# A change to a kernel

A Trainium2 kernel in raw Bass. Each change is traced through the code before it is run; then its result is given, and at the end why.

## The inputs

From the reference program:

~~~python
kernel_name = 'mk_flamingo_gated_d2_seqx_r4_679b9d'
~~~

The reference program's inputs, by name, type and shape:

~~~text
x: float32 [4, 1024, 256]
ctx_768: float32 [4, 77, 192]
g_xattn: float32 [2]
g_ffn: float32 [2]
L0_xattn_Wq: float32 [256, 256]
L0_xattn_bq: float32 [256]
L0_xattn_Wk: float32 [192, 256]
L0_xattn_bk: float32 [256]
L0_xattn_Wv: float32 [192, 256]
L0_xattn_bv: float32 [256]
L0_xattn_Wo: float32 [256, 256]
L0_xattn_bo: float32 [256]
L0_ffn_Wg: float32 [256, 8]
L0_ffn_W1: float32 [8, 256, 1024]
L0_ffn_b1: float32 [8, 1024]
L0_ffn_W2: float32 [8, 1024, 256]
L0_ffn_b2: float32 [8, 256]
L1_xattn_w_q: float32 [256, 1024]
L1_xattn_w_kv: float32 [192, 2048]
L1_xattn_w_out: float32 [1024, 256]
L1_xattn_b_out: float32 [256]
L1_ffn_W_in: float32 [256, 1024]
L1_ffn_b_in: float32 [1024]
L1_ffn_W_out: float32 [1024, 256]
L1_ffn_b_out: float32 [256]
~~~

## The kernel

This version passes the check below. Parts that the changes do not touch are left out, as marked.

~~~python
import itertools
from contextlib import ExitStack
import concourse.bass as bass
from concourse import mybir
F32 = mybir.dt.float32
BF16 = mybir.dt.bfloat16
I32 = mybir.dt.int32
I16 = mybir.dt.int16
U32 = mybir.dt.uint32
ALU = mybir.AluOpType
ACT = mybir.ActivationFunctionType
AX = mybir.AxisListType.X
RMAX = bass.bass_isa.ReduceOp.max
P = 128
B, N, D = 4, 1024, 256
KEYS, DC = 77, 192
TILES = B * N // P
# ... lines 18 to 20 left out
ROWS = HEADS * KEYS
RCH = -(-ROWS // P)
# ... lines 23 to 37 left out
MAGIC = 1.5 * 2.0 ** 23
def wait(eng, sem, value):
    if isinstance(value, int) and value <= 0:
        return
    eng.wait_ge(sem, value)
# ... lines 43 to 58 left out
def blocks_of(hpg):
    out = []
    for g in range(HEADS // hpg):
        lo, hi = g * hpg * KEYS, (g + 1) * hpg * KEYS
        out += [(c, g) for c in range(RCH) if c * P < hi and (c + 1) * P > lo]
# ... lines 64 to 72 left out
def prologue(nc, io, C, ctx_rows):
    with ExitStack() as ctx:
        m = Mem(nc, ctx, C.sems, "pro")
        ps = m.ps("ps", [P, 2, 512])
        loaded, ones_set, ident_set, turned, copied = (m.sem(x) for x in ("loaded", "ones", "ident", "turned", "copied"))
        ones_row = m.sem("ones_row")
        C.ctx_copied, C.ones_row = copied, ones_row
# ... lines 80 to 84 left out
        def _(pool):
            pool.memset(C.ident[:, :], 0.0).then_inc(ones_set, 1)
# ... lines 87 to 89 left out
            pool.affine_select(out=C.ident[:, :], in_=C.ident[:, :], compare_op=ALU.not_equal, fill=1.0, base=0,
# ... lines 91 to 93 left out
        def _(pe):
            pe.wait_ge(loaded, 16)
            pe.wait_ge(ident_set, 1)
            for b in range(B):
                if b >= 2:
                    pe.wait_ge(copied, 2 * (b - 1))
                for k, (at, n) in enumerate(CTX_K):
                    pe.transpose(ps[0:n, b % 2, k * KEYS:(k + 1) * KEYS], ctx_rows[:, b, at:at + n],
                                 C.ident[0:KEYS, 0:KEYS]).then_inc(turned, 1)
# ... lines 103 to 109 left out
def attention(nc, C, x_in, x_out, w, gate_col, split, v_dram, ahead, w_next, g_in):
# ... lines 111 to 116 left out
    first_of = [c * P // PAIR for c in range(RCH)]
    blocks = [(c, q, i) for c in range(RCH) for i, q in enumerate((first_of[c], first_of[c] + 1))
# ... lines 119 to 123 left out
    RING, SKEW, NZ = 8, 3, 3
    with ExitStack() as ctx:
# ... lines 126 to 134 left out
        v_flat = split["w1s"][:, E * KD - 2, :, :].rearrange("p c f -> p (c f)").bitcast(F32)[:, 0:B * RCH * dh].rearrange(
            "p (b c d) -> p b c d", b=B, c=RCH)
# ... lines 137 to 139 left out
        vmask = m.sb("vmask", [P, RCH, HEADS])
        kblk = m.sb("kblk", [P, 2, ng, PAIR])
        vmask4 = m.sb("vmask4", [P, RCH, 4])
        vblk = m.sb("vblk", [P, 2, RCH, 2, 32])
# ... lines 144 to 154 left out
        z = m.sb("z", [P, NZ, ROWS])
        ssum = m.sb("ssum", [P, HEADS])
        rsum = m.sb("rsum", [P, 2, HEADS])
        pT = m.sb("pT", [P, RCH, P])
# ... lines 159 to 163 left out
        ps_p = m.ps("ps_p", [P, 2, 512])
        scores = ps_sc[:, :, 0:BANK].rearrange("p j (x k) -> p j x k", k=KEYS)
        ps_vo = m.ps("ps_vo", [P, 512])
        ps_x, ps_q = ps_xq[:, 0:D], ps_xq[:, D:2 * D]
        ps_v, ps_o = ps_vo[:, 0:D], ps_vo[:, D:2 * D]
        keys_in, weights_in, gbo_done = m.sem("keys_in"), m.sem("weights_in"), m.sem("gbo_done")
        queries_in = m.sem("queries_in")
        gates_in, tanh_done = m.sem("gates_in"), m.sem("tanh_done")
        v_out = [m.sem(f"v_out{i}") for i in range(B // 2)]
        v_in = [m.sem(f"v_in{i}") for i in range(B // 2)]
        x_loaded = [m.sem(f"x_loaded{i}") for i in range(RING)]
        x_stored = [m.sem(f"x_stored{i}") for i in range(2)]
        ahead_in = m.sem("ahead_in")
        piece_in = [m.sem(f"piece_in{i}") for i in range(2)]
        names = ("stats_done", "mean_done", "veps_done", "rstd_done", "shift_done", "xn_done", "turned_x", "xnT_done", "q_done",
                 "qT_done", "k_proj", "kT_done", "k_done", "v_proj", "v_rows_done", "v_done", "scores_done", "max_done", "mx_done", "z_done",
                 "zc_done", "exp_done", "sum_done", "rsum_done", "norm_done", "turned_p", "pT_done", "pv_done",
                 "attn_done", "o_done", "xo_done", "xb_done", "mask_step", "kmask_done", "limit_set", "hi_done", "lo_done")
        s = {n: m.sem(n) for n in names}
        N_WEIGHTS = 8
        block = C.block
        def run(eng, slot):
            for T in range(TILES + SKEW):
                slot(T, T % TPB, T // TPB)
        def has(T):
            return 0 <= T < TILES
        def load_projection(eng, dst, name, bias, sem):
            for k, (at, n) in enumerate(CTX_K):
                eng.dma_start(dst[0:n, k, :], w[name][at:at + n, :]).then_inc(sem, 16)
            eng.dma_start(dst[DC - P:DC - P + 1, 1, :], w[bias].unsqueeze(0)).then_inc(sem, 16)
        @block.sync
        def _(sp):
            def load(T, r):
                sp.dma_start(x[:, r, :], x_in[T * P:(T + 1) * P, :]).then_inc(x_loaded[r], 16)
            def load_ahead():
                for i in range(2):
                    sp.wait_ge(x_stored[i], 16 * AHEAD_ROWS // 2)
                sp.dma_start(ahead["x"][:, :, :], x_out[0:AHEAD_ROWS * P, :].rearrange("(t p) d -> p t d", p=P)).then_inc(ahead_in, 16)
            def load_ahead_weights(g):
                cols = slice(g * P, (g + 1) * P)
                for k, (at, n) in enumerate(CTX_K):
                    sp.dma_start(ahead["wkv"][0:n, g, k, :, :],
                                 w_next["wkv"].rearrange("c (o n) -> c o n", o=2)[at:at + n, :, cols]).then_inc(ahead_in, 16)
                sp.dma_start(ahead["wq"][:, g, :, :], w_next["wq"].rearrange("(k p) n -> p k n", p=P)[:, :, cols]).then_inc(ahead_in, 16)
                sp.dma_start(ahead["wo"][:, g, :], w_next["wo"][g * P:(g + 1) * P, :]).then_inc(ahead_in, 16)
            def store_values(pair):
                sp.wait_ge(s["v_rows_done"], pair + 1)
                for b in (2 * pair, 2 * pair + 1):
                    sp.dma_start(v_dram[b].rearrange("(h k) d -> k h d", h=HEADS),
                                 v_rows[:, b, :].rearrange("k (h d) -> k h d", h=HEADS)).then_inc(v_out[pair], 16)
            def load_values(pair):
                whole = (RCH - 1) * P
                sp.wait_ge(v_out[pair], 32)
                for b in (2 * pair, 2 * pair + 1):
                    sp.dma_start(v_flat[:, b, 0:RCH - 1, :], v_dram[b, 0:whole, :].rearrange("(c p) d -> p c d", p=P)
                                 ).then_inc(v_in[pair], 16)
                    sp.dma_start(v_flat[0:ROWS - whole, b, RCH - 1, :], v_dram[b, whole:ROWS, :]).then_inc(v_in[pair], 16)
            load(0, 0)
            load_projection(sp, wk, "wk", "bk", keys_in)
            load(1, 1)
            for i in range(2):
                sp.dma_start(g_row[:, 2 * i:2 * i + 2], g_in[i].partition_broadcast(P)).then_inc(gates_in, 16)
            sp.dma_start(wo[:, :, :], w["wo"].rearrange("(g p) n -> p g n", p=P)).then_inc(weights_in, 16)
            for r in range(2, RING - SKEW):
                load(r, r)
            def slot(T, t, b):
                if has(T):
                    wait(sp, s["hi_done"], 2 * (T - 1))
                    wait(sp, s["lo_done"], 2 * (T - 1))
                    sp.dma_start(stage[:, t % 2, 0, :],
                                 split["w1"].rearrange("e (c p) f -> (e c) p f", p=P)
                                 [bass.ds(b * (TPB // 2) + t // 2, 1), :, t % 2 * 512:(t % 2 + 1) * 512]
                                 .rearrange("o p f -> p (o f)")).then_inc(piece_in[t % 2], 16)
                    sp.dma_start(stage[:, t % 2, 1, :].rearrange("p (g d) -> p g d", d=D),
                                 split["w2"].rearrange("e (g p) d -> p (e g) d", p=P)
                                 [:, bass.ds(T * 2, 2), :]).then_inc(piece_in[t % 2], 16)
                if has(T - SKEW):
                    sp.wait_ge(s["xo_done"], T - SKEW + 1)
                    sp.dma_start(x_out[(T - SKEW) * P:(T - SKEW + 1) * P, :],
                                 xo[:, (t - SKEW) % 2, :]).then_inc(x_stored[(t - SKEW) % 2], 16)
                    if has(T + RING - SKEW):
# ... lines 245 to 253 stand in the diff
                if T == 7:
                    load_values(1)
                if T == TILES - 6:
                    load_ahead()
                if T in (TILES - 5, TILES - 4):
                    load_ahead_weights(T - (TILES - 5))
            run(sp, slot)
            sp.wait_ge(ahead_in, 16 * (1 + 2 * 4))
            for i in range(2):
                sp.wait_ge(x_stored[i], 16 * TILES // 2)
        @block.gpsimd
        def _(pool):
            def power(T, u):
                pool.wait_ge(s["veps_done"], T + 1)
                wait(pool, s["xn_done"], T - 1)
                pool.tensor_tensor(rstd[:, u:u + 1], veps[:, u:u + 1], C.half[:, 0:1], ALU.pow).then_inc(s["rstd_done"], 1)
            pool.memset(kmask8[:, :], 1.0).then_inc(s["mask_step"], 1)
            pool.memset(vmask[:, :, :], 1.0).then_inc(s["mask_step"], 1)
            pool.memset(v_flat[:, :, RCH - 1, :], 0.0).then_inc(s["mask_step"], 1)
            pool.memset(vmask4[:, :, :], 0.0).then_inc(s["mask_step"], 1)
            pool.wait_ge(s["mask_step"], 4)
            pool.affine_select(out=kmask8[:, :], in_=kmask8[:, :], compare_op=ALU.is_ge, fill=0.0, base=0,
                               pattern=[[-dh, hpg]], channel_multiplier=1).then_inc(s["mask_step"], 1)
            pool.wait_ge(s["mask_step"], 5)
            pool.affine_select(out=kmask8[:, :], in_=kmask8[:, :], compare_op=ALU.is_ge, fill=0.0, base=dh - 1,
                               pattern=[[dh, hpg]], channel_multiplier=-1).then_inc(s["mask_step"], 1)
            power(0, 0)
            power(1, 1)
            pool.affine_select(out=vmask[:, :, :], in_=vmask[:, :, :], compare_op=ALU.is_ge, fill=0.0, base=0,
                               pattern=[[P, RCH], [-KEYS, HEADS]], channel_multiplier=1).then_inc(s["mask_step"], 1)
            pool.wait_ge(s["mask_step"], 7)
            pool.affine_select(out=vmask[:, :, :], in_=vmask[:, :, :], compare_op=ALU.is_ge, fill=0.0, base=KEYS - 1,
                               pattern=[[-P, RCH], [KEYS, HEADS]], channel_multiplier=-1).then_inc(s["mask_step"], 1)
            pool.wait_ge(s["mask_step"], 8)
            for c in range(RCH):
                h0 = 2 * first_of[c]
                n = min(4, HEADS - h0)
                pool.tensor_copy(vmask4[:, c, 0:n], vmask[:, c, h0:h0 + n]).then_inc(s["mask_step"], 1)
            pool.wait_ge(weights_in, 16 * N_WEIGHTS)
            pool.wait_ge(tanh_done, 1)
            pool.tensor_scalar(gbo[:, :], gbo[:, :], C.gate[:, gate_col:gate_col + 1], None,
                               ALU.mult).then_inc(gbo_done, 1)
            pool.wait_ge(gbo_done, 1)
            def slot(T, t, b):
                u = t % 2
                if has(T + 2):
                    power(T + 2, u)
                if has(T):
                    pool.wait_ge(s["xn_done"], T + 1)
                    pool.tensor_tensor(x[:, t, :], x[:, t, :], gbo[:, :], ALU.add).then_inc(s["xb_done"], 1)
                    pool.wait_ge(s["hi_done"], 2 * T + 1)
                    w1, w2 = split["w1s"], split["w2s"]
                    at, cols = T // 2, slice(u * 512, (u + 1) * 512)
                    pool.tensor_tensor(w1[:, at, 1, cols], stage[:, u, 0, :], w1[:, at, 0, cols],
                                       ALU.subtract).then_inc(s["lo_done"], 1)
                if has(T - 1):
                    v = (t - 1) % 2
                    pool.wait_ge(s["rsum_done"], T)
                    zt = z[:, (T - 1) % NZ, :].rearrange("p (h k) -> p h k", k=KEYS)
                    pool.tensor_tensor(zt, zt, rsum[:, v, :].unsqueeze(2).broadcast_to((P, HEADS, KEYS)),
                                       ALU.mult).then_inc(s["norm_done"], 1)
                if has(T):
                    pool.wait_ge(s["hi_done"], 2 * T + 2)
                    pool.tensor_tensor(w2[:, 2 * T:2 * T + 2, D:2 * D],
                                       stage[:, u, 1, :].rearrange("p (g d) -> p g d", d=D),
                                       w2[:, 2 * T:2 * T + 2, 0:D], ALU.subtract).then_inc(s["lo_done"], 1)
            run(pool, slot)
        @block.tensor
        def _(pe):
            def turn_x(T):
                pe.wait_ge(s["xn_done"], T + 1)
                wait(pe, s["qT_done"], T)
                for k in range(KD):
                    mm = pe.transpose(ps_x[:, k * P:(k + 1) * P], xn[:, k * P:(k + 1) * P], C.ident[:, :])
                mm.then_inc(s["turned_x"], 1)
# ... lines 329 to 335 stand in the diff
                    n = (b1 - b0) * KEYS
                    out = ps_p[:, 0, g * KEYS:(g + 1) * KEYS] if b1 == 1 else ps_p[:, bank + g, 0:n]
                    for k, rows in enumerate(ctx_rows):
                        mm = pe.matmul(out, wk[0:rows, k, g * P:(g + 1) * P], C.ctxT[0:rows, k, b0:b1, :],
                                       start=(k == 0), stop=(k == 1))
                mm.then_inc(s["k_proj"], 1)
            def values(pair, bank):
                for b in (2 * pair, 2 * pair + 1):
                    for k, rows in enumerate(ctx_rows):
                        mm = pe.matmul(ps_p[0:KEYS, bank, b % 2 * D:(b % 2 + 1) * D], C.ctxT[0:rows, k, b, :],
                                       wv[0:rows, k, :], start=(k == 0), stop=(k == 1))
                mm.then_inc(s["v_proj"], 1)
            pe.wait_ge(C.ctx_copied, 2 * B)
            pe.wait_ge(C.ones_row, 1)
            pe.wait_ge(keys_in, 16 * 3)
            keys(0, 1, 0)
            turn_x(0)
            pe.wait_ge(queries_in, 32)
            def slot(T, t, b):
                u = t % 2
                if has(T):
                    pe.wait_ge(s["xnT_done"], T + 1)
                    for g in range(ng):
                        for k in range(KD):
                            mm = pe.matmul(ps_q[:, g * P:(g + 1) * P], wq[:, k, g * P:(g + 1) * P], xnT[:, k, :],
                                           start=(k == 0), stop=(k == KD - 1))
                    mm.then_inc(s["q_done"], 1)
                if has(T - 3):
                    pe.wait_ge(s["attn_done"], T - 2)
                    for g in range(ng):
                        mm = pe.matmul(ps_o, attnT[:, g, :], wo[:, g, :], start=(g == 0), stop=(g == ng - 1))
                    mm.then_inc(s["o_done"], 1)
                if has(T):
                    pe.wait_ge(s["qT_done"], T + 1)
                    if t == 0:
                        pe.wait_ge(s["k_done"], b + 1)
                    wait(pe, s["z_done"], T)
                    for g in range(ng):
                        for j in range(LANES):
                            lane = slice(32 * j, 32 * j + 32)
                            mm = pe.matmul(ps_sc[:, j, g * PAIR:(g + 1) * PAIR], qT[lane, g, :], kblk[lane, b % 2, g, :],
                                           start=True, stop=True)
                    mm.then_inc(s["scores_done"], 1)
                if has(T - 2):
                    pe.wait_ge(s["norm_done"], T - 1)
# ... lines 381 to 393 stand in the diff
                        pe.wait_ge(s["v_done"], bv + 1)
                    ready = 0
                    for i in turns:
                        c, q, half = blocks[i]
                        j, g = q // ng, q % ng
                        if c // 4 >= ready:
                            pe.wait_ge(s["pT_done"], 3 * (T - 2) + c // 4 + 1)
                            ready = c // 4 + 1
                        mine = [cc for cc, qq, _ in blocks if qq == q]
                        n = min(P, ROWS - c * P)
                        mm = pe.matmul(ps_v[32 * j:32 * j + 32, g * P:(g + 1) * P], vblk[0:n, bv % 2, c, half, :], pT[0:n, c, :],
                                       start=(c == mine[0]), stop=(c == mine[-1]))
                    mm.then_inc(s["pv_done"], 1)
                if T == 0:
                    pe.wait_ge(weights_in, 16 * N_WEIGHTS)
                    values(0, 1)
                if T == 1:
                    values(1, 0)
                    pe.wait_ge(s["v_rows_done"], 2)
                    keys(1, B, 0)
            run(pe, slot)
        @block.scalar
        def _(act):
            def normal(T, u, r):
                act.wait_ge(s["shift_done"], T + 1)
                wait(act, s["turned_x"], T)
                act.activation(xn[:, :], x[:, r, :], ACT.Identity, scale=rstd[:, u:u + 1],
                               bias=shift[:, u:u + 1]).then_inc(s["xn_done"], 1)
            act.dma_start(wq[:, :, :], w["wq"].rearrange("(k p) n -> p k n", p=P)).then_inc(queries_in, 16)
            with nc.allow_non_contiguous_dma(reason="a short bias, one element to a partition"):
                act.dma_start(bq[:, :], w["bq"].rearrange("(g p) -> p g", p=P)).then_inc(queries_in, 16)
            for g in range(ng):
                for k, (at, n) in enumerate(CTX_K):
                    act.dma_start(wv[0:n, k, :].rearrange("p (j g d) -> p g j d", j=LANES, g=ng)[:, g, :, :],
                                  w["wv"][at:at + n, g * P:(g + 1) * P].rearrange("p (j d) -> p j d", j=LANES)
                                  ).then_inc(weights_in, 16)
                act.dma_start(wv[DC - P:DC - P + 1, 1, :].rearrange("p (j g d) -> p g j d", j=LANES, g=ng)[:, g, :, :],
                              w["bv"].unsqueeze(0)[:, g * P:(g + 1) * P].rearrange("p (j d) -> p j d", j=LANES)
                              ).then_inc(weights_in, 16)
            act.dma_start(gbo[:, :], w["bo"].partition_broadcast(P)).then_inc(weights_in, 16)
            def v_copy(pair):
                act.wait_ge(s["v_proj"], pair + 1)
                act.activation(v_rows[:, 2 * pair:2 * pair + 2, :].rearrange("p b d -> p (b d)"),
                               ps_p[0:KEYS, 1 - pair, :], ACT.Copy).then_inc(s["v_rows_done"], 1)
            act.wait_ge(gates_in, 32)
            act.activation(C.gate[:, :], g_row[:, :], ACT.Tanh).then_inc(tanh_done, 1)
            normal(0, 0, 0)
            act.wait_ge(queries_in, 32)
            def slot(T, t, b):
                u = t % 2
                if has(T - 3):
                    act.wait_ge(s["pv_done"], T - 2)
                    wait(act, s["o_done"], T - 3)
                    act.activation(attnT[:, :, :].rearrange("p g t -> p (g t)"), ps_v, ACT.Copy).then_inc(s["attn_done"], 1)
                if has(T + 1):
                    normal(T + 1, 1 - u, (t + 1) % RING)
                if has(T):
                    act.wait_ge(s["q_done"], T + 1)
                    wait(act, s["scores_done"], T)
                    for g in range(ng):
                        ins = act.activation(qT[:, g, :], ps_q[:, g * P:(g + 1) * P], ACT.Identity, bias=bq[:, g:g + 1])
                    ins.then_inc(s["qT_done"], 1)
                if has(T - 1):
                    zt = z[:, (T - 1) % NZ, :]
                    act.wait_ge(s["z_done"], T)
                    act.activation(zt, zt, ACT.Relu, scale=-1.0).then_inc(s["zc_done"], 1)
                    act.wait_ge(s["zc_done"], T)
                    act.activation(zt, zt, ACT.Exp, scale=-scale).then_inc(s["exp_done"], 1)
                if has(T - 2):
# ... lines 463 to 481 stand in the diff
                                   ACT.Copy).then_inc(s["hi_done"], 1)
                if T == 0:
                    v_copy(0)
                if T == 1:
                    v_copy(1)
                    act.wait_ge(s["k_proj"], 2)
                    act.activation(kT[:, :, 1:B, :].rearrange("p g b k -> p g (b k)"), ps_p[:, 0:ng, 0:(B - 1) * KEYS],
                                   ACT.Copy).then_inc(s["kT_done"], 1)
            run(act, slot)
        @block.vector
        def _(dve):
            def ln_stats(T, u, r, turn):
                dve.wait_ge(x_loaded[r], 16 * (turn + 1))
                dve.bn_stats(stats[:, u, :], x[:, r, :]).then_inc(s["stats_done"], 1)
                dve.wait_ge(s["stats_done"], T + 1)
            def ln_mean(T, u):
                dve.bn_aggr(mv[:, u, :], stats[:, u, :]).then_inc(s["mean_done"], 1)
                dve.wait_ge(s["mean_done"], T + 1)
                dve.tensor_scalar(veps[:, u:u + 1], mv[:, u, 1:2], EPS, None, ALU.add).then_inc(s["veps_done"], 1)
            def ln_shift(T, u):
                dve.wait_ge(s["rstd_done"], T + 1)
                wait(dve, s["xn_done"], T - 1)
                dve.tensor_scalar(shift[:, u:u + 1], mv[:, u, 0:1], rstd[:, u:u + 1], -1.0, ALU.mult,
                                  ALU.mult).then_inc(s["shift_done"], 1)
            def block_keys(b):
                wait(dve, s["scores_done"], TPB * (b - 1))
                if b:
                    dve.wait_ge(s["kT_done"], 1)
                    rows = kT[:, :, b, :]
                else:
                    dve.wait_ge(s["mask_step"], 6)
                    dve.tensor_reduce(kmask[:, :], kmask8[:, :].rearrange("p (j i) -> p i j", i=2), AX,
                                      ALU.add).then_inc(s["kmask_done"], 1)
                    dve.wait_ge(s["kmask_done"], 1)
                    dve.wait_ge(s["k_proj"], 1)
                    rows = ps_p[:, 0, 0:ng * KEYS].rearrange("p (g k) -> p g k", g=ng)
                dve.tensor_tensor(kblk[:, b % 2, :, :].rearrange("p g (h k) -> p g h k", k=KEYS),
                                  rows.unsqueeze(2).broadcast_to((P, ng, 2, KEYS)),
                                  kmask[:, :].unsqueeze(1).unsqueeze(3).broadcast_to((P, ng, 2, KEYS)),
                                  ALU.mult).then_inc(s["k_done"], 1)
            def block_values(b):
                dve.wait_ge(v_in[b // 2], 64)
                wait(dve, s["pv_done"], TPB * (b - 1))
                if b == 0:
                    dve.wait_ge(s["mask_step"], 8 + RCH)
                ins = dve.tensor_tensor(vblk[:, b % 2, :, :, :].rearrange("p c i (h d) -> p c (i h) d", d=dh),
                                        v_flat[:, b, :, :].unsqueeze(2).broadcast_to((P, RCH, 4, dh)),
                                        vmask4[:, :, :].unsqueeze(3).broadcast_to((P, RCH, 4, dh)), ALU.mult)
                ins.then_inc(s["v_done"], 1)
            def sums(T, v):
                dve.wait_ge(s["exp_done"], T + 1)
                dve.tensor_reduce(ssum[:, :], z[:, T % NZ, :].rearrange("p (h k) -> p h k", k=KEYS), AX,
                                  ALU.add).then_inc(s["sum_done"], 1)
                dve.wait_ge(s["sum_done"], T + 1)
                wait(dve, s["norm_done"], T - 1)
                dve.reciprocal(rsum[:, v, :], ssum[:, :]).then_inc(s["rsum_done"], 1)
            def turned(T):
                dve.wait_ge(s["turned_x"], T + 1)
                wait(dve, s["q_done"], T)
                dve.tensor_copy(xnT[:, :, :].rearrange("p k t -> p (k t)"), ps_x).then_inc(s["xnT_done"], 1)
            ln_stats(0, 0, 0, 0)
            ln_mean(0, 0)
            ln_shift(0, 0)
            ln_stats(1, 1, 1, 0)
            ln_mean(1, 1)
            block_keys(0)
            turned(0)
            ln_shift(1, 1)
            dve.wait_ge(tanh_done, 1)
            dve.memset(limit[:, :], CLAMP / scale).then_inc(s["limit_set"], 1)
            dve.wait_ge(s["limit_set"], 1)
            def slot(T, t, b):
                u = t % 2
                if has(T + 2):
                    ln_stats(T + 2, u, (t + 2) % RING, b + (t + 2) // RING)
                if has(T + 2):
                    ln_mean(T + 2, u)
                if T == 2:
                    block_values(0)
                if t == 3 and b + 1 < B:
# ... lines 562 to 583 left out
                if has(T):
# ... lines 585 to 589 left out
                    if has(T - NZ):
                        dve.wait_ge(s["turned_p"], 3 * (T - NZ + 1))
                    dve.scalar_tensor_tensor(
                        out=z[:, T % NZ, :].rearrange("p (j x k) -> p j x k", j=LANES, k=KEYS), in0=scores, scalar=-CLAMP / scale,
# ... lines 594 to 596 left out
def routing(nc, C, x1_dram, xn_dram, wg, w, folded, ahead):
# ... lines 598 to 616 left out
    with ExitStack() as ctx:
# ... lines 618 to 660 left out
        both = m.sb("both", [P, TILES, E])
# ... lines 662 to 683 left out
        C.rows_stored, C.row_chunks = xn_stored, NCH // 2
# ... lines 685 to 794 left out
        def _(pe):
            def turn(i):
                pe.wait_ge(s["xn_done"], 2 * i + 2)
                wait(pe, s["xT_done"], i - 1)
                for j in range(2 * KD):
                    T, k = 2 * i + j // KD, j % KD
                    mm = pe.transpose(ps_x[:, i % 2, j * P:(j + 1) * P], row(T)[:, k * P:(k + 1) * P], C.ident[:, :])
# ... lines 802 to 811 left out
            def turn_back(q):
                pe.wait_ge(s["lT_copied"], q + 1)
                wait(pe, s["exp_done"], q)
                pe.transpose(ps_l[:, 0:P], lT[:, q % 2, :], C.ident[:, :]).then_inc(s["logits_done"], 1)
# ... lines 816 to 818 left out
            def project(g):
# ... lines 820 to 832 left out
                for k in range(KD):
                    rows = wq[:, u, k, :] if g < RING_H else wq_late[:, k, cols]
                    mm = pe.transpose(ps_f[:, at, k * P:(k + 1) * P], rows, C.ident[:, :])
# ... lines 836 to 924 left out
        def _(act):
            def project(g):
                u = g % 2
                for i, (dst, n, by) in enumerate(((kT, B * KEYS, 1.0), (vT, B * KEYS, 1.0), (wqT, D, 64 ** -0.5))):
                    act.wait_ge(filled, proj_at[g] + i + 1)
                    act.activation(dst[:, u, :], ps_f[:, (proj_at[g] + i) % NF, 0:n], ACT.Copy, scale=by).then_inc(emptied, 1)
            def fold_keys(g):
                for k in range(KD):
                    wait(act, k_stored[k], 16 * g)
                    for i in range(2):
                        fill = out_at[g] + 2 * k + i
                        act.wait_ge(filled, fill + 1)
                        act.activation(kst[:, k, :, i * KEYS:(i + 1) * KEYS],
                                       ps_f[:, fill % NF, 0:B * KEYS].rearrange("p (b n) -> p b n", b=B),
                                       ACT.Copy).then_inc(emptied, 1)
            def fold_values(g):
                for q in range(4):
# ... lines 942 to 945 left out
                    act.activation(vst[0:KEYS, i, 2 * pair:2 * pair + 2, :].rearrange("p b d -> p (b d)"),
                                   ps_f[0:KEYS, fill % NF, :], ACT.Copy).then_inc(emptied, 1)
            def high(i):
                act.wait_ge(s["turned"], i + 1)
                wait(act, s["lT_done"], i // 2 - 1)
                act.activation(xT[:, i % 4, :], ps_x[:, i % 2, :], ACT.Copy).then_inc(s["xT_done"], 1)
            project(0)
            for q in range(QUADS + 2):
# ... lines 954 to 956 left out
                if 1 <= q <= QUADS:
                    act.wait_ge(s["lT_done"], q)
                    wait(act, s["logits_done"], q - 2)
                    act.activation(lT[:, (q - 1) % 2, :], ps_lT[:, 0:P], ACT.Copy).then_inc(s["lT_copied"], 1)
# ... lines 961 to 974 left out
            def times_place(q, v):
                act.wait_ge(s["high_done"], q + 1)
                act.activation(high_tok[:, v, :, :, 0, :], high_hot[:, v, :, :, :], ACT.Copy,
# ... lines 978 to 1004 left out
        def _(dve):
# ... lines 1006 to 1029 left out
            def link(ins):
                steps[0] += 1
                ins.then_inc(s["step"], 1)
# ... lines 1033 to 1128 left out
def experts(nc, C, xn_dram, y_dram, split, b1, b2, w_in, w_out, folded):
# ... lines 1130 to 1142 left out
    with ExitStack() as ctx:
# ... lines 1144 to 1170 left out
        names = ("bias_in", "b2_in", "b1_turned", "b1_done", "b1_now_done", "w1_now_done", "turned_x", "xhi_done",
# ... lines 1172 to 1178 left out
        C.slots_stored = stored
# ... lines 1180 to 1186 left out
        def has(j):
            return 0 <= j < NST
# ... lines 1189 to 1264 left out
        def _(pool):
            def step(j, v, n):
                if not has(j):
                    return
                if has(j - 2):
                    pool.wait_ge(s["turned_x"], j - 1)
# ... lines 1271 to 1281 left out
        def _(pe):
            def turn_x(j, v, n):
# ... lines 1284 to 1286 left out
                for u in subs(j):
                    pe.wait_ge(gathered[v][u], 16 * (n + 1))
                    for k in range(KD):
                        mm = pe.transpose(ps_x[:, v, k * SLOT_T + u * P:k * SLOT_T + (u + 1) * P],
                                          xg[:, v, u, k * P:(k + 1) * P], C.ident[:, :])
                mm.then_inc(s["turned_x"], 1)
            def turn_w(n, v):
                pe.wait_ge(job_loaded[v], 16 * (n // 2 + 1))
                for f in range(2):
                    for k in range(KD):
                        at = k * COLS_IN + f * P
                        mm = pe.transpose(ps_x[:, v, f * D + k * P:f * D + (k + 1) * P], job_in[:, v, at:at + P], C.ident[:, :])
# ... lines 1299 to 1331 left out
            pe.transpose(ps_y[:, 0, 0:E * FCH], b1_rows[:, :], C.ident[0:E * FCH, 0:E * FCH]).then_inc(s["b1_turned"], 1)
# ... lines 1333 to 1346 left out
        def _(act):
            act.wait_ge(s["b1_turned"], 1)
            act.activation(b1T[:, :, :].rearrange("p e c -> p (e c)"), ps_y[:, 0, 0:E * FCH], ACT.Copy).then_inc(s["b1_done"], 1)
            def high_x(j, v):
                act.wait_ge(s["turned_x"], j + 1)
                wait(act, s["h_done"], HB * j)
                act.activation(xhi[:, :, slots(j)], rows[:, v, :, slots(j)], ACT.Copy).then_inc(s["xhi_done"], 1)
            def step(j, v, n):
                if isinstance(j, int) and j == 0:
                    high_x(0, 0)
                if has(j):
                    act.wait_ge(s["b1_now_done"], j + 1)
                    wait(act, s["y_done"], sub_at(j - 1))
                    for i in range(HB):
                        act.wait_ge(s["h_done"], HB * j + i + 1)
                        wait(act, s["hlo_done"], HB * (j - 1) + i + 1)
                        for f in (2 * i, 2 * i + 1):
                            ins = act.activation(h[:, f, slots(j)], hidden[:, i, f % 2, slots(j)],
                                                 ACT.Gelu_apprx_tanh, bias=b1_now[:, v, f:f + 1])
                        ins.then_inc(s["gelu_done"], 1)
                        act.wait_ge(s["gelu_done"], HB * j + i + 1)
                        act.activation(hhi[:, v, 2 * i:2 * i + 2, slots(j)], h[:, 2 * i:2 * i + 2, slots(j)],
                                       ACT.Copy).then_inc(s["hhi_done"], 1)
                if has(j + 1):
                    high_x(j + 1, 1 - v)
                if SPLIT0 <= j < JOBS:
                    act.wait_ge(job_loaded[v], 16 * (n + 1))
                    wait(act, job_stored[v], outputs_before(j))
                    act.activation(job_hi[:, v, 0:PW], job_in[:, v, 0:PW], ACT.Copy).then_inc(s["job_high"], 1)
            run(act, step)
        @block.vector
        def _(dve):
# ... lines 1379 to 1394 left out
            def link(ins):
                steps[0] += 1
                ins.then_inc(s["w_step"], 1)
# ... lines 1398 to 1408 left out
            def job(n, v, turn):
# ... lines 1410 to 1421 left out
                elif n < IN0:
# ... lines 1423 to 1427 left out
                    for f in range(f0, f1):
                        part = job_in[:, v, (f - f0) * D:(f - f0 + 1) * D]
                        ins = dve.tensor_scalar(part, part, w_scale[:, 1, f:f + 1], MAGIC, ALU.mult, ALU.add)
                    link(ins)
# ... lines 1432 to 1473 left out
def folded_attention(nc, C, x1_dram, y_dram, x_out, folded, bo, gate_col, b_next, gate_next, b_in):
    RING, GR, LAST, AHEAD = 8, 4, 4, 4
    NSB = len(SB)
    with ExitStack() as ctx:
        m = Mem(nc, ctx, C.sems, "a1")
        k_now = m.sb("k_now", [P, 2, KD, 2, ROWS], BF16)
        v_now = m.sb("v_now", [P, 2, 2, RCH, D], BF16)
# ... lines 1481 to 1498 left out
        phi = m.sb("phi", [P, RCH, P], BF16)
        plo = m.sb("plo", [P, RCH, P], BF16)
# ... lines 1501 to 1504 left out
        ps_p = m.ps("ps_p", [P, 3, 512])
# ... lines 1506 to 1512 left out
        names = ("half_done", "x2_done", "stats_done", "mean_done", "veps_done", "rstd_done", "xn_done", "turned_x",
                 "xhi_done", "xlo_done", "w_loaded", "scores_done", "nmx_done", "exp_done",
                 "rsum_done", "norm_done", "turned_p", "phi_done", "plo_done", "o_done", "xo_done", "xob_done", "xb_done",
                 "ostats_done", "omean_done", "oveps_done", "orstd_done", "xn_out", "amax_done")
        s = {n: m.sem(n) for n in names}
        full = [(0, 0, 4, P), (1, 4, 8, P), (2, 8, RCH - 1, P), (2, RCH - 1, RCH, ROWS - (RCH - 1) * P)]
        C.attended, C.attended_stored = s, x_stored
# ... lines 1520 to 1523 left out
        def has(T):
            return not isinstance(T, int) or 0 <= T < TILES
        @block.sync
        def _(sp):
# ... lines 1528 to 1533 left out
            def load_values(b):
                whole = (RCH - 1) * P
                for hl, name in enumerate(("vhi", "vlo")):
                    rows = folded[name].rearrange("p c -> (p c)").rearrange("(b n d) -> b n d", b=B, d=D)[b]
                    sp.dma_start(v_now[:, b % 2, hl, 0:RCH - 1, :], rows[0:whole, :].rearrange("(c p) d -> p c d", p=P)
                                 ).then_inc(v_loaded[b % 2], 16)
                    sp.dma_start(v_now[0:ROWS - whole, b % 2, hl, RCH - 1, :], rows[whole:ROWS, :]).then_inc(v_loaded[b % 2], 16)
# ... lines 1541 to 1623 left out
        def _(pe):
            def turn_x(T, u):
                pe.wait_ge(s["xn_done"], T + 1)
                wait(pe, s["xlo_done"], T)
                for k in range(KD):
                    mm = pe.transpose(ps_x[:, k * P:(k + 1) * P], xn[:, u, k * P:(k + 1) * P], C.ident[:, :])
                mm.then_inc(s["turned_x"], 1)
            turn_x(0, 0)
            def slot(T, t, b):
                u = t % 2
                if has(T - 2):
                    pe.wait_ge(s["norm_done"], T - 1)
                    for j, c0, c1, n in full:
                        if c0 < RCH - 1:
                            wait(pe, s["plo_done"], 3 * (T - 3) + j + 1)
                        for c in range(c0, c1):
                            mm = pe.transpose(ps_p[0:n, j, c % 4 * P:(c % 4 + 1) * P], z[:, u, c * P:c * P + n],
                                              C.ident[:, :])
                        if c1 != RCH - 1:
                            mm.then_inc(s["turned_p"], 1)
# ... lines 1644 to 1657 left out
                if has(T - 2):
# ... lines 1659 to 1662 left out
                    for j, c0, c1, n in full:
                        if c0 < RCH - 1:
                            pe.wait_ge(s["plo_done"], 3 * (T - 2) + j + 1)
                        for c in range(c0, c1):
                            for pp, hl in ((phi, 0), (phi, 1), (plo, 0)):
                                last = c == RCH - 1 and pp is plo
# ... lines 1669 to 1673 left out
        def _(act):
            def high_x(T, u):
                act.wait_ge(s["turned_x"], T + 1)
                wait(act, s["scores_done"], NSB * (T - 1))
                act.activation(xhi[:, u, :, :].rearrange("p k t -> p (k t)"), ps_x[:, 0:D],
                               ACT.Copy).then_inc(s["xhi_done"], 1)
            high_x(0, 0)
            def slot(T, t, b):
                u = t % 2
                if has(T - 2):
                    wait(act, s["o_done"], T - 2)
                    for j, c0, c1, n in full:
                        if c0 < RCH - 1:
                            act.wait_ge(s["turned_p"], 3 * (T - 2) + j + 1)
                        ins = act.activation(phi[0:n, c0:c1, :].rearrange("p c t -> p (c t)"),
                                             ps_p[0:n, j, c0 % 4 * P:(c0 % 4 + c1 - c0) * P], ACT.Copy)
                        if c1 != RCH - 1:
                            ins.then_inc(s["phi_done"], 1)
                def exponentials(j):
# ... lines 1693 to 1695 left out
                    for h in range(*SB[j]):
                        ins = act.activation(z[:, u, h * KEYS:(h + 1) * KEYS],
                                             ps_sc[:, j, (h - SB[j][0]) * KEYS:(h - SB[j][0] + 1) * KEYS], ACT.Exp,
                                             bias=nmx[:, h:h + 1], accum_out=ssum[:, u, h:h + 1])
                    ins.then_inc(s["exp_done"], 1)
# ... lines 1701 to 1709 left out
        def _(dve):
# ... lines 1711 to 1729 left out
            def ln(T, u, r):
                dve.wait_ge(s["rstd_done"], T + 1)
                wait(dve, s["turned_x"], T - 1)
# ... lines 1733 to 1746 left out
            def slot(T, t, b):
# ... lines 1748 to 1770 left out
                for bank, (h0, h1) in enumerate(SB):
                    if has(T - 2):
                        for j, c0, c1, n in full:
                            if j == bank:
                                if c0 < RCH - 1:
                                    dve.wait_ge(s["phi_done"], 3 * (T - 2) + j + 1)
                                ins = dve.tensor_tensor(plo[0:n, c0:c1, :].rearrange("p c t -> p (c t)"),
                                                        ps_p[0:n, j, c0 % 4 * P:(c0 % 4 + c1 - c0) * P],
                                                        phi[0:n, c0:c1, :].rearrange("p c t -> p (c t)"), ALU.subtract)
                        ins.then_inc(s["plo_done"], 1)
# ... lines 1781 to 1816 left out
def ffn(nc, C, x3_dram, out_dram):
# ... lines 1818 to 1820 left out
    with ExitStack() as octx:
# ... lines 1822 to 1826 left out
        def steps_of(dve, sem, count, amax_all, out, tmp):
            for ins in (lambda: dve.tensor_scalar(tmp[:, 0:1], amax_all[:, 0:1], 1e-8, None, ALU.max),
# ... lines 1829 to 1831 left out
                ins().then_inc(sem, 1)
# ... lines 1833 to 1835 left out
        with ExitStack() as ctx:
# ... lines 1837 to 1863 left out
            def has(g):
                return not isinstance(g, int) or 0 <= g < NG
# ... lines 1866 to 1914 left out
            def _(pe):
                def largest(i):
                    pe.wait_ge(s["amax1_done"], i + 1)
                    pe.transpose(ps_h[0:1, 0, 0:P], amax1[:, i:i + 1], C.ident[:, :]).then_inc(s["amax_turned"], 1)
                    pe.wait_ge(s["row_done"], i + 1)
                    pe.transpose(ps_h[:, 1, 0:1], amax_row[:, i, :], C.ident[0:1, 0:1]).then_inc(s["all_done"], 1)
                def step(g, v):
                    if has(g):
                        for p in range(2):
                            pe.wait_ge(s["rounded"], g * 2 + p + 1)
                            wait(pe, s["lo_done"], g * 2 + p - 3)
                            for k in range(KD):
                                for r in range(2):
                                    mm = pe.transpose(ps_x[:, v, p, (2 * k + r) * P:(2 * k + r + 1) * P],
                                                      xr[:, v, p, r, k * P:(k + 1) * P], C.ident[:, :])
# ... lines 1930 to 1945 left out
            def _(act):
                def step(g, v):
                    if has(g):
                        wait(act, s["h_done"], (g - 1) * FCH)
                        for p in range(2):
                            act.wait_ge(s["turned"], g * 2 + p + 1)
                            act.activation(xhi[:, v, :, p * 2 * P:(p + 1) * 2 * P],
                                           ps_x[:, v, p, :].rearrange("p (k t) -> p k t", k=KD), ACT.Copy).then_inc(s["hi_done"], 1)
# ... lines 1954 to 1964 left out
        with ExitStack() as ctx:
# ... lines 1966 to 1983 left out
            def has(g):
                return 0 <= g < NG
# ... lines 1986 to 2009 left out
            def _(act):
# ... lines 2011 to 2014 left out
                def high(g, v, f):
# ... lines 2016 to 2021 left out
                    act.activation(hhi[:, v, f, :], integer(g, f), ACT.Copy,
# ... lines 2023 to 2087 left out
def program(nc, io, out):
# ... lines 2089 to 2098 left out
    with ExitStack() as ctx:
        C = Consts()
        C.sems = []
        m = Mem(nc, ctx, C.sems, "all")
        C.ident = m.sb("ident", [P, P])
        C.ones = m.sb("ones", [P, P])
        C.half = m.sb("half", [P, TPB])
        C.gate = m.sb("gate", [P, 4])
        C.ctxT = m.sb("ctxT", [P, 2, B, KEYS])
        C.top = m.sb("top", [P, TOPK, TILES])
        C.slots = m.sb("slots", [P, TOPK, TILES], I32)
        C.expert = m.sb("expert", [P, NST], I32)
        C.token_of = m.sb("token_of", [P, NSUB], I32)
        C.wi_step = m.sb("wi_step", [P, FCH])
        C.wo_step = m.sb("wo_step", [P, FCH])
# ... lines 2114 to 2133 left out
        C.wi_q = m.sb("wi_q", [P, KD, F], BF16)
        C.wo_q = m.sb("wo_q", [P, FCH, D], BF16)
        C.b_in = m.sb("b_in", [P, FCH])
        C.xn4 = m.sb("xn4", [P, TILES, D])
        C.xn4_max = m.sb("xn4_max", [P, TILES])
# ... lines 2139 to 2160 left out
~~~

## The check

Each version is built for the chip and then run in the instruction-level simulator with its race detector on. The run must end, and the outputs must be finite and agree with the reference within bounds. A version can fail by a data race, a semaphore race, a deadlock, NaN or inf, wrong values, a read of memory that it has not written, or a refusal by the build. The simulator fills memory that was never written with NaN and refuses most reads of bytes that still belong to an earlier tile.

## Change 1, to the kernel above

~~~diff
--- before.py
+++ after.py
@@ -245,9 +245,9 @@
                         load(T + RING - SKEW, (t - SKEW) % RING)
                 elif T + RING - SKEW < RING:
                     load(T + RING - SKEW, T + RING - SKEW)
-                if T == 0:
+                if T == 1:
                     store_values(0)
-                if T == 1:
+                if T == 2:
                     load_values(0)
                 if T == 5:
                     store_values(1)
@@ -329,7 +329,8 @@
             def turn_p(T, j):
                 for c in range(4 * j, min(RCH, 4 * j + 4)):
                     n = min(P, ROWS - c * P)
-                    mm = pe.transpose(ps_p[0:n, j % 2, c % 4 * P:(c % 4 + 1) * P], z[:, T % NZ, c * P:c * P + n], C.ident[:, :])
+                    out = ps_p[0:n, j, c % 4 * P:(c % 4 + 1) * P] if j < 2 else ps_q[0:n, c % 4 * P:(c % 4 + 1) * P]
+                    mm = pe.transpose(out, z[:, T % NZ, c * P:c * P + n], C.ident[:, :])
                 mm.then_inc(s["turned_p"], 1)
             def keys(b0, b1, bank):
                 for g in range(ng):
@@ -381,13 +382,14 @@
                     if T == 2:
                         pe.wait_ge(s["kT_done"], 1)
                     for j in range(2):
-                        wait(pe, s["pT_done"], 3 * (T - 3) + 3 - j)
+                        wait(pe, s["pT_done"], 3 * (T - 3) + j + 1)
                         turn_p(T - 2, j)
+                    pe.wait_ge(s["qT_done"], min(T + 1, TILES))
+                    wait(pe, s["xnT_done"], min(T + 1, TILES))
+                    turn_p(T - 2, 2)
                 if has(T + 1):
                     turn_x(T + 1)
                 if has(T - 2):
-                    pe.wait_ge(s["pT_done"], 3 * (T - 2) + 1)
-                    turn_p(T - 2, 2)
                     wait(pe, s["xo_done"], T - 2)
                     bv = (T - 2) // TPB
                     if t == 2:
@@ -463,19 +465,17 @@
                     wait(act, s["pv_done"], T - 2)
                     act.wait_ge(s["turned_p"], 3 * (T - 2) + 1)
                     act.activation(pT[:, 0:4, :].rearrange("p c t -> p (c t)"), ps_p[:, 0, :], ACT.Copy).then_inc(s["pT_done"], 1)
+                if has(T - 2):
+                    act.wait_ge(s["turned_p"], 3 * (T - 2) + 2)
+                    act.activation(pT[:, 4:8, :].rearrange("p c t -> p (c t)"), ps_p[:, 1, :], ACT.Copy).then_inc(s["pT_done"], 1)
                 if has(T):
                     act.wait_ge(piece_in[u], 32 * (T // 2 + 1))
                     act.activation(split["w1s"][:, T // 2, 0, u * 512:(u + 1) * 512],
                                    stage[:, u, 0, :], ACT.Copy).then_inc(s["hi_done"], 1)
                 if has(T - 2):
-                    for j in range(1, 3):
-                        act.wait_ge(s["turned_p"], 3 * (T - 2) + j + 1)
-                        if j < 2:
-                            ins = act.activation(pT[:, 4 * j:4 * j + 4, :].rearrange("p c t -> p (c t)"), ps_p[:, j, :],
-                                                 ACT.Copy)
-                        else:
-                            ins = act.activation(pT[:, RCH - 2:RCH, :].rearrange("p c t -> p (c t)"), ps_p[:, 0, 0:2 * P], ACT.Copy)
-                        ins.then_inc(s["pT_done"], 1)
+                    act.wait_ge(s["turned_p"], 3 * (T - 2) + 3)
+                    act.wait_ge(s["turned_x"], min(T + 2, TILES))
+                    act.activation(pT[:, RCH - 2:RCH, :].rearrange("p c t -> p (c t)"), ps_q, ACT.Copy).then_inc(s["pT_done"], 1)
                 if has(T):
                     act.activation(split["w2s"][:, 2 * T:2 * T + 2, 0:D],
                                    stage[:, u, 1, :].rearrange("p (g d) -> p g d", d=D),
~~~

### Trace

1. The hunks, in the diff's order.
- SP: `store_values(0)` moves from slot 0 to slot 1 and `load_values(0)` from slot 1 to slot 2. This touches `v_rows`, `v_dram`, `v_flat`, `v_out[0]`, `v_in[0]`.
- PE `turn_p`: j=2 now writes `ps_q` instead of `ps_p` bank 0.
- PE slot: the waits before j=0 and j=1 become `3*(T-3)+j+1`. `turn_p(T-2, 2)` moves before `turn_x(T+1)`, behind waits on `qT_done` and `xnT_done`. Its `pT_done` wait goes.
- ACT slot: the copy of bank 1 moves before the w1 copy. The third copy reads `ps_q` after a wait on `turned_x`.

2. Shapes. z is read as `LANES` × `ng` pairs of `PAIR` columns; with 4 lanes, 2 groups and 2 heads per pair there are 16 heads. ROWS = 16·77 = 1232 and RCH = 10. `turn_p(…, 2)` covers c=8 (n=128) and c=9 (n=1232−1152=80). `c % 4` gives 0 and 1, so the columns are 0:128 and 128:256 of `ps_q`, whose width is D=256. They fit exactly. Input z, `C.ident` and the output are fp32, so the transpose is legal.

3. ACT copies all 128 partitions of `ps_q`. Were partitions 80..127 of columns 128:256 ever written? The q matmuls of slot T wrote `ps_q[:, P:2P]` on all partitions, and slots 32 and 33 still hold tile 31's q there. The bytes are finite leftovers. They land in `pT[80:128, 9, :]`, and the matmul takes `pT[0:n, c, :]` with n=80, so nothing uses them.

4. Banks 0 and 1 of `ps_p`. At T=5, j=0 waits for `pT_done` 3·2+1=7, the bank 0 copy of tile 2. j=1 waits for 8, the bank 1 copy of tile 2. Bank 0 no longer holds chunk 8, so 7 suffices. At T=2 the values are −2 and −1, which `wait` skips; there `kT_done` 1 covers ACT's read of the keys in `ps_p`. `v_copy(0)` and `v_copy(1)` precede that ACT instruction and are also covered: `values(1, 0)` is followed by a wait for `v_rows_done` 2.

5. Can `turn_p(T-2, 2)` overwrite q before it is read? It waits for `qT_done` T+1, which ACT raises on the last `qT` activation. The `xnT_done` T+1 wait puts the DVE read of `ps_x`, in the same bank, before it. At T=32 and 33 both are capped at 32, the last count. No write-after-read is left open.

6. Can a PE write meet ACT's new read of `ps_q`? Two writers follow in PE order. `turn_x(T+1)` writes `ps_x`, same 2 KiB bank; ACT waits for `turned_x` T+2, which is that transpose's count (T=5: tile 6, count 7). At T=31, 32 and 33 the cap 32 is right because no `turn_x` follows tile 31. The second writer is the q matmul of slot T+1. Before it, the pv loop visits chunk 8 or 9 and so waits for `pT_done` 3(T-2)+3, the `ps_q` copy itself. In the tail, the next `turn_p` j=2 follows the same wait. Both close.

7. Accumulation bits. A `first_mm` write clears the whole bank's bits over its quadrants, as the Trainium skill's PSUM page states. Is a group open in `ps_xq` when the transposes land? The q matmuls have ended with `stop=(k == KD - 1)`, and the next q group starts with `start=(k == 0)`. Nothing accumulates across them.

8. Can DVE meet ACT in that bank? `turned(T+1)` waits for `turned_x` T+2 and `q_done` T+1, then reads `ps_x`. ACT's new copy waits for `turned_x` T+2 and reads `ps_q`. Both are released by the same increment, and no printed wait orders the two reads. The passing order kept them apart: `turn_x(T+1)` came after `qT_done` T+1, and q of T+1 after `xnT_done`. The columns are disjoint and both accesses are reads, so no value depends on the order. The Trainium skill's PSUM page says that two readers on one bank and quadrant collide on the chip too. Whether the simulator's detector counts a read against a read is not shown, and the DVE slot's lines around `turned` are left out. This stays a real risk of a bank conflict.

9. `pT` reuse. Copy 0 waits for `pv_done` T-2, the pv of tile T-3. Copies 1 and 2 follow on ACT behind that wait. Each pv chunk waits for counts 3(T-2)+1, +2 or +3, which match the three copies in order. `turned_p` still rises by three per tile, in PE order, so DVE's `3 * (T - NZ + 1)` wait for the z slot keeps its meaning.

10. Deadlock, slot T. ACT does `normal(T+1)`, qT, exp of T-1, copies 0 and 1, w1 high, then waits for `turned_p` +3 and `turned_x` T+2. PE reaches `turn_x(T+1)` needing `norm_done` T-1, `qT_done` T+1, `xnT_done` T+1 and `xn_done` T+2. ACT has issued its share of these before its wait, and PE waits for no copy of the current tile before `turn_x`. `norm_done` T-1 comes from the pool's slot T-1, which needs `hi_done` 2(T-1)+1 from ACT's slot T-1. That slot in turn needs only `turned_x` T+1. The later w1 copy delays the pool's slot T, whose norm is for tile T-1 and is not needed until PE slot T+1. No cycle.

11. The value DMAs. SP slot 1 waits for `v_rows_done` 1 from ACT slot 0. SP slot 2 first waits for `hi_done` 2 and `lo_done` 2, both from slot 0 of ACT and pool. It then waits for `v_out[0]` 32 and issues four loads, 64 on `v_in[0]`. DVE's `block_values(0)` at T=2 waits for 64; nothing in SP's path needs DVE's slot 2. The pool memset of `v_flat` precedes: `block_keys(0)` waits for `mask_step` 6, scores wait for `k_done`, and values(0), `v_rows_done` and the store follow. Pair 1 in slots 5 and 7 is untouched.

12. Weighing. Data, counts and progress close by the printed lines. The riskiest new access is ACT's read of `ps_q`. Against PE writes it is closed by `act.wait_ge(s["turned_x"], min(T + 2, TILES))` and by the pv loop's third `pT_done` wait. Against DVE's read of `ps_x` no line closes it, and only a detector that counts two reads would stop there. The forecast leans to a pass, with a bank conflict as the chief alternative.

Verdict before the run: it passes the check (chance of passing: 66 in 100).

### Result

The version failed with a data race.

~~~text
PsumBankConflict: PSUM bank conflict (core 0): DVE READ(a0_ps_xq) and the earlier Activation READ(a0_ps_xq) both use PSUM bank 4, partitions 0-31, and nothing orders them: the earlier instruction is Activation instruction #35 and engine DVE is only synchronized with Activation instructions through #29.
Prior Instruction I-2676 : ACT Activation wait:S[a0_turned_x]>=4 out=[dt.float32@a0_pT_set+1024:[[1280, 128], [1, 256]]] in=[dt.float32@a0_ps_xq_set+256:[[512, 128], [1, 256]], 0, 1, 0] func=ActivationFunctionType.Copy  update:S[a0_pT_done]++1
Current Instruction I-3509 : DVE TensorCopy wait:S[a0_q_done]>=3 out=[dt.float32@a0_xnT_set:[[256, 128], [1, 256]]] in=[dt.float32@a0_ps_xq_set:[[512, 128], [1, 256]]]  update:S[a0_xnT_done]++1
~~~

## Trying a fix

Step 8 found this fault. In the message, DVE's copy waiting for `q_done` 3 is `turned(3)`; Activation #35, waiting for `turned_x` 4, is slot 2's `ps_q` copy, in bank 4. A repair that leaves both reads in this bank must order this pair; DVE can wait for that copy's `pT_done` 3.

~~~diff
--- before.py
+++ after.py
@@ -539,4 +539,5 @@
                 dve.wait_ge(s["turned_x"], T + 1)
                 wait(dve, s["q_done"], T)
+                wait(dve, s["pT_done"], 3 * (T - 2))
                 dve.tensor_copy(xnT[:, :, :].rearrange("p k t -> p (k t)"), ps_x).then_inc(s["xnT_done"], 1)
             ln_stats(0, 0, 0, 0)
~~~

`turned(T + 1)` now waits for `pT_done` 3(T-1), exactly the `ps_q` copy of ACT slot T. In the other direction `turn_p(T - 2, 2)` already waits for `xnT_done`. The new risk is a cycle: that copy needs `z_done` T, `pv_done` T-2, a stage piece and `turned_x` T+2, none of which needs `turned(T + 1)`. The left-out order in the DVE slot and a later conflict hidden by this one remain small doubts. Chance of passing: 86 in 100.

The patched version passed the check.

The run confirms that the `pT_done` wait closes the reported pair and that no left-out line makes it a deadlock; the patched version was not run on a chip. The patch cures the fault. It gives up any overlap of `turned(T+1)` with ACT's third `pT` copy, and ties it to the w1 copy and stage piece ahead of that copy. Change 1's moved stores, loads and transposes stay, though no hunk was tested alone.

## Why change 1 failed

The deciding rule is in the message and on the Trainium skill's PSUM page: two engines may not use one bank and quadrant together, and two reads count as well. Before the change ACT's third copy read `ps_p[:, 0, 0:2 * P]`, in another bank than `ps_x`. On a chip, reads that overlap would raise `PSUM_COLLISION` and mostly return wrong data.

The trace in hindsight. Step 8 had the exact pair and then discounted it: "Whether the simulator's detector counts a read against a read is not shown". The check lists a data race as a failure, and the PSUM page cited there counts ACT and VectorE reads. Its "no value depends on the order" is false for a chip, where colliding readers mostly get wrong data. The left-out DVE lines were a fair doubt, and the message settled it: none of them orders the pair. Step 12 repeated the error by calling the unclosed pair only an alternative to a pass.

Step 10 says that ACT slot T-1 "needs only `turned_x` T+1". That is false. The w1 copy stands before that wait, and it needs among others `q_done` T, `z_done` T-1, `turned_p` 3(T-3)+2 and a stage piece. Its conclusion that there is no cycle stands, as the patched run ended with an added wait.

Step 6 stands for the PE writes, which are all that it treats. Step 9 stands as well.

To carry over. When a copy is moved to another PSUM region, list every engine's accesses to that bank in the same 32-partition quadrants, at any column and reads included. For each pair from two different engines, find the wait that orders them, both for the accesses before the moved copy and for those after it. Two waits met by the same increment order nothing between their engines.
